# A change to a kernel

A Trainium2 kernel in raw Bass for eight cores. Each change is traced through the code before it is run; then its result is given, and at the end why.

## The inputs

The reference program's inputs, by name, type and shape, before any split over the cores:

~~~text
x: float32 [16, 56, 56, 384]
L0_conv_w_h: float32 [384, 384]
L0_conv_b_h: float32 [384]
L0_conv_w_c: float32 [384, 384]
L0_conv_b_c: float32 [384]
L0_conv_w_r1: float32 [384, 96]
L0_conv_b_r1: float32 [96]
L0_conv_w_r2: float32 [96, 1152]
L0_conv_b_r2: float32 [1152]
L0_conv_w_p: float32 [384, 384]
L0_conv_b_p: float32 [384]
~~~

## The kernel

This version passes the check below. Parts that the changes do not touch are left out, as marked.

~~~python
import numpy as np
import concourse.bass as bass
from concourse import mybir
from contextlib import ExitStack
WINDOW_W, WINDOW_C = 5, 20
LOW, HIGH = WINDOW_C // 2, WINDOW_C - WINDOW_C // 2 - 1
SHIFT_PERIOD = 8
SHIFTS = (-2, -1, 0, 1, 2, 1, 0, -1)
MOVED = tuple(r for r in range(SHIFT_PERIOD) if SHIFTS[r])
STILL = tuple(r for r in range(SHIFT_PERIOD) if not SHIFTS[r])
GROUPS = 32
EPS = 1e-5
TINY = 2.0 ** -63
P = 128
CORES = 8
ERF_TOP = (-2.72614225801306e-10, 2.77068142495902e-08, -2.10102402082508e-06, -5.69250639462346e-05,
           -7.34990630326855e-04, -2.95459980854025e-03, -1.60960333262415e-02)
ERF_LOW = (0.0, 0.0, -1.45660718464996e-05, -2.13374055278905e-04, -1.68282697438203e-03,
           -7.37332916720468e-03, -1.42647390514189e-02)
def geometry(shape):
    B, H, W, C = shape
    g = dict(B=B, H=H, W=W, C=C, KT=C // P, NPX=H * W, ROWS=8)
    g["PITCH"] = W + 2
    g["CHUNKS"] = H // g["ROWS"]
    g["CPX"] = g["ROWS"] * W
    return g
def edge_rows(C):
    KT, rows, at = C // P, [], 0
    for k in range(KT - 1):
        rows.append((k, P - LOW, LOW, at))
        at += LOW
    for k in range(1, KT):
        rows.append((k, 0, HIGH, at))
        at += HIGH
    return rows, at
def channel_slabs(C):
    KT, each = C // P, P // SHIFT_PERIOD
    def block(t, r):
        return [t * P + q * SHIFT_PERIOD + r for q in range(each)]
    last = [block(KT - 1, r) for r in MOVED]
    more = SHIFT_PERIOD - len(MOVED)
    slabs = [sum([block(t, r) for r in MOVED] + last[more * t:more * (t + 1)], []) for t in range(KT - 1)]
    rest = sum(last[more * (KT - 1):], [])
    return slabs, rest, [c for c in range(C) if c % SHIFT_PERIOD in STILL]
def constant_blob(g):
    C, KT, W, H = g["C"], g["KT"], g["W"], g["H"]
    blobs, at = ([], []), {}
    def put(name, a, blob=0):
        full = np.zeros((P, a.shape[1]), np.float32)
        full[:a.shape[0]] = a
        n = sum(b.shape[1] for b in blobs[blob])
        blobs[blob].append(full)
        at[name] = (n, n + a.shape[1])
# ... lines 54 to 70 left out
        edge = np.zeros((P, P))
# ... lines 72 to 93 left out
    def __init__(self, eng, sem, per_image, image):
        self.eng, self.sem, self.per, self.base, self.k = eng, sem, per_image, per_image * image, 0
    def __call__(self, ins):
        self.k += 1
        ins.then_inc(self.sem, 1)
    def settle(self):
        self.eng.wait_ge(self.sem, self.base + self.k)
    def then(self, ins):
        self(ins)
        self.settle()
    def end(self):
        assert self.k == self.per, (self.k, self.per)
def build(nc, g, at, xP, whT, whsT, wcT, w_p, w_r1, w_r2, vecs, blob, ones, outP):
    f32, f16, bf16 = mybir.dt.float32, mybir.dt.float16, mybir.dt.bfloat16
    ALU, ACT, AX = mybir.AluOpType, mybir.ActivationFunctionType, mybir.AxisListType
    B, H, W, C, KT, NPX = (g[k] for k in ("B", "H", "W", "C", "KT", "NPX"))
    ROWS, CHUNKS, CPX, PITCH = (g[k] for k in ("ROWS", "CHUNKS", "CPX", "PITCH"))
    assert B == 2
    CQ = w_r1.shape[1]
    BANK = 512
    HALO = 2 * W
    SLAB = ROWS * PITCH
    LEAD = WINDOW_W
    ROW = LEAD + SLAB
    WS = 64.0
    GM = KT * CHUNKS
    NF = 2 * KT
    SLOT = (0, 1, 2, 0, 1, 2, 1)
    SLOTS = 3
    USES = [SLOT.count(s) for s in range(SLOTS)]
    slabs, rest, still = channel_slabs(C)
    FULL, REST = len(slabs), len(rest)
    REST_K = 3 * REST
    NH = FULL * P + REST_K
    EACH = P // SHIFT_PERIOD
    STILL_AT, STILL_STEP = STILL[0], STILL[1] - STILL[0]
    XG0, XG1, XH, XA = 14, 14, 12, 10
    READS = ((0, 1, 2, 3, 4, 5, 6), (6, 5, 4, 0, 1, 2, 3))
    STAGED = (4, 5, 6)
    END = CHUNKS - 1
    LAST = CHUNKS * B - 1
    WIDE = END - 1
    EDGES, EDGE_N = edge_rows(C)
    LOWROW = P // 2
    EDGE_K = LOWROW + EDGE_N
# ... lines 139 to 141 left out
    with ctx:
        def sb(name, shape, dt=f32):
            return ctx.enter_context(nc.sbuf_tensor(name, shape, dt))
        def sem(name):
            return ctx.enter_context(nc.semaphore(name))
# ... lines 147 to 150 left out
        def part_of_arena(name):
            a = 0
            for other, n in parts.items():
                if other == name:
                    return arena[:, a:a + n]
                a += n
# ... lines 157 to 181 left out
        edge = sb("edge", [P, 2, 2, SLAB])
        def ratio_rows(flat):
            return flat.rearrange("p (t n) -> p t n", t=KT)
# ... lines 185 to 237 left out
        ps_md = ctx.enter_context(nc.psum_tensor("ps_md", [P, 4, BANK], f32))
        ps_nums = ctx.enter_context(nc.psum_tensor("ps_nums", [P, KT, BANK], f32))
# ... lines 240 to 243 left out
        ps_p = ctx.enter_context(nc.psum_tensor("ps_p", [P, BANK], f32))
        fold_ps = [*ps_num, *ps_den]
        spare_edge = sh[:, :, :, :].rearrange("p s k n -> p (s k n)")
        E_N = 2 * SLAB
        second = ratio_rows(spare_edge[:, 4 * E_N:4 * E_N + 2 * KT * ROW].bitcast(f32))
        def squares(done):
            return second if done >= CHUNKS and (done - CHUNKS) % 2 == 0 else xq
        def squares_last(done):
            return max((d + 1 for d in range(done) if squares(d) is squares(done)), default=0)
        buffers = [(sums[:, b, :, :, :], edge[:, b, :, :]) for b in range(2)]
        for b in range(2):
            a, e = (b + 1) * 2 * SLAB, b * 2 * E_N
            buffers.append((hl[:, :, :, a:a + 2 * SLAB].bitcast(f32).rearrange("p t q n -> p q t n"),
                            spare_edge[:, e:e + 2 * E_N].bitcast(f32).rearrange("p (q n) -> p q n", q=2)))
        def buffer(done):
            if done < CHUNKS:
                return buffers[2 if done == END else done % 2]
            return buffers[(3, 0, 1, 2)[(done - CHUNKS) % 4]]
        def window_sums(done):
            return buffer(done)[0][:, 0, :, :] if done < CHUNKS else image1_sums[done - CHUNKS]
        def last_use(done):
            return max((d for d in range(done) if buffer(d)[0] is buffer(done)[0]), default=None)
        def lent(t, start, n, parts=P):
            return x1_flat[0:parts, t * NPX + start:t * NPX + start + n]
        def by_tile(a):
            return a.rearrange("p (t n) -> p t n", t=KT)
        wh_in, wp_in = (by_tile(lent(n, 0, KT * C)) for n in range(2))
        wr1 = by_tile(lent(0, 2 * KT * C, KT * CQ))
        def k(name, parts=P):
            a, b = at[name]
            return cst[0:parts, a:b]
        def k16(name):
            a, b = at[name]
            return one16[:, a:b]
# ... lines 278 to 284 left out
        def rows_of(a, lead):
            return a[:, lead:lead + SLAB].rearrange("p (r w) -> p r w", w=PITCH)[:, :, 0:W]
        def high(a):
            return a.bitcast(bf16).rearrange("p (n h) -> p n h", h=2)[:, :, 1]
        def windows(a):
            return a.rearrange("p (r w) -> p r w", w=PITCH)[:, :, WINDOW_W // 2:WINDOW_W // 2 + W]
        def shifted(eng, slot, times):
            eng.wait_ge(s_sh[slot], 16 * len(MOVES) * times)
            eng.wait_ge(s_shr[slot], 16 * len(REST_MOVES) * times)
        def folded(c):
            return (REST_K if c == FULL else P), (KT + c if c < KT else c - KT)
        def staged(img, d):
            return img > 0 and d in STAGED
        def x_chunk(img, d, part):
            if staged(img, d):
                return stg[:, STAGED.index(d), :, part, :]
            return hl[:, :, part, HALO + d * CPX:HALO + (d + 1) * CPX]
        def x_loaded(img, c):
            return xin[:, c % 2, :, :] if img else first_x[c]
        def x1_rows(kt, c):
            return rows_of(x1[:, c, kt, :], LEAD)
        def ratio_tile(done, n):
            return rows_of(ratio(done)[:, n, :], LEAD)
        def ratio_all(done):
            return ratio(done)[:, :, LEAD:ROW].rearrange("p t (r w) -> p t r w", w=PITCH)[:, :, :, 0:W]
        def all_pixels(banks):
            return banks[:, :, 0:CPX].rearrange("p t (r w) -> p t r w", w=W)
        def pixels(bank):
            return bank.rearrange("p (r w) -> p r w", w=W)
        def ratio(done):
            return ratios[done % len(ratios)]
# ... lines 316 to 363 left out
        s_g = sem("gates_ready")
        s_gh = sem("gated_high_written")
        s_gl = sem("gated_low_written")
        s_gc = sem("w_c_gated")
        s_gz = sem("still_channels_added")
        s_b = sem("bias_product")
        s_br = sem("bias_ready")
        s_f = sem("fold_product")
        s_fd = sem("fold_diagonal")
        s_fh = sem("fold_high")
        s_fl = sem("fold_low")
        s_mm = sem("projected")
        s_yb = sem("mean_taken_off")
        s_me = sem("x1_written")
        s_st1 = sem("x1_stats_written")
        s_stc = sem("staged_copied")
        s_x1z = sem("x1_pads_cleared")
        s_rz = sem("ratio_pads_cleared")
        s_s = [sem(f"sums_written{b}") for b in range(B)]
        s_fix = sem("cut_sums_completed")
        s_q = sem("squares_written")
        s_qw = sem("square_sums_written")
        s_tap = sem("cut_windows_scaled")
        s_sq = sem("sums_squared")
        s_lo = sem("num_sums_low_written")
        s_e = [sem(f"edges_copied{b}") for b in range(2)]
        s_ep = [sem(f"edges_copied_by_pool{b}") for b in range(2)]
        s_el = sem("edges_low_written")
        s_den = sem("den_ready")
        s_num = sem("num_ready")
        s_ln = sem("log_written")
        s_rec = sem("reciprocal_written")
        s_rat = sem("ratio_written")
        s_st = [sem(f"x1_stored{c}") for c in range(CHUNKS)]
        s_acc = [sem(f"ratio_added{b}") for b in range(len(ratios))]
        s_out = sem("last_out_written")
        s_last = sem("last_out_stored")
        def den_bank(done, n):
            if done == LAST:
                return (ps_m[0], ps_p, ps_m[1])[n][:, 0:CPX]
            return (ps_dens[:, n, :] if done >= WIDE else ps_den[(KT * done + n) % 2])[:, 0:CPX]
        def logged(done, n):
            if done < WIDE:
                return KT * done + n
            return KT * WIDE + done - WIDE + (n if done == LAST else min(n, 1))
        def wait(eng, s, value):
            if value > 0:
                eng.wait_ge(s, value)
        ROUND_READ = ("read:0 read:1 read:2 read:3 read:4 read:5 read:6 moments0 lost norm0 pads hidden gate bias",)
        ROUND_FOLD = ("fold:0 late:5 fold:1 late:6 fold:2 fold:3 fold:4 fold:5",)
        ROUND_FIRST = (
            "project:0.0 keep:0.0 read:0 project:0.1 keep:0.1 project:0.2 keep:0.2 read:1",
            "project:1.0 keep:1.0 read:2 project:1.1 keep:1.1 project:1.2 keep:1.2 window:0@1",
            "project:2.0 keep:2.0 read:3 project:2.1 keep:2.1 project:2.2 keep:2.2 window:1@1",
            "project:3.0 keep:3.0 read:4 project:3.1 keep:3.1 read:5 project:3.2 keep:3.2",
            "project:4.0 keep:4.0 read:6 project:4.1 keep:4.1 moments0 lost project:4.2 keep:4.2",
            "project:5.0 keep:5.0 norm0 project:5.1 keep:5.1 project:5.2 keep:5.2 pads hidden",
            "project:6.0 keep:6.0 gate shift:2 project:6.1 keep:6.1 bias project:6.2 keep:6.2",
        )
        ROUND_BOTH = (
            "staged moments1 fold:0 fold:1 gather norm1 fold:2 fold:3 fold:4 fold:5 clear square:0 fix:0 project:0.0 keep:0.0 "
            "ssq:0 energy:0 project:0.1 keep:0.1 edges:0 low:0 square:1 fix:1 project:0.2 keep:0.2 ssq:1 energy:1 edge:0 "
            "edges:1 low:1 window:0@2 project:1.0 keep:1.0 project:1.1 keep:1.1 project:1.2 keep:1.2 window:1@2",
        ) + tuple(
            f"tile:{c}.0 tile:{c}.1 tile:{c}.2 window:{c + 2} fix:{c + 2} square:{c + 2} quotient:{c}.0 quotient:{c}.1 "
            f"quotient:{c}.2 edge:{c + 1} project:{c + 2}.0 keep:{c + 2}.0 project:{c + 2}.1 keep:{c + 2}.1 ssq:{c + 2} energy:{c + 2} "
            f"edges:{c + 2} project:{c + 2}.2 keep:{c + 2}.2 add:{c} low:{c + 2} "
            + (f"window:{c + 2}@2" if c < END - 3 else f"window:{END} fix:{END} square:{END}")
            for c in range(END - 2)) + (
            f"project:{END}.0 keep:{END}.0 energy:{END} project:{END}.1 keep:{END}.1 ssq:{END} window:{END - 1}@2 "
            f"project:{END}.2 keep:{END}.2 edge:{END - 1} edges:{END}",)
        A, Z = END - 2, END - 1
        ROUND_LAST = (
            f"moments1 tile:{A}.0@1 quotient:{A}.0@1 tile:{A}.1@1 gather norm1 fix:0 square:0 quotient:{A}.1@1 "
            f"tile:{A}.2@1 ssq:0 energy:0 edges:0 quotient:{A}.2@1 edge:{END}@1 add:{A}@1 dens:{Z}@1 nums:{Z}@1 square:1 "
            f"logs:{Z}@1 fix:1 window:{END} ratio:{Z}@1 edge:0 ssq:1 energy:1 edges:1 add:{Z}@1 dens:{END}@1 nums:{END}@1 "
            f"logs:{END}@1 ratio:{END}@1 add:{END}@1 fix:2 square:2",
        ) + tuple(f"dens:{c} " + (f"ahead:{END} " if c == END - 1 else "")
                  + f"nums:{c} logs:{c} energy:{c + 2} edge:{c + 1} ssq:{c + 2} edges:{c + 2} ratio:{c} add:{c} "
                  f"fix:{c + 3} square:{c + 3}" for c in range(CHUNKS))
        BY_CHUNK = ("add", "ahead", "low", "square", "window", "fix", "ssq", "energy", "edges", "edge", "tile", "quotient", "dens", "nums", "logs", "ratio")
        def items(words, i):
            for word in " ".join(words).split():
                word, _, img = word.partition("@")
                what, _, at_ = word.partition(":")
                c, _, n = at_.partition(".")
                c, n = int(c or 0), int(n or 0)
                if what not in BY_CHUNK or c < CHUNKS:
                    yield (what, c, n), int(img or i)
        def rounds(do):
            for words, i in ((ROUND_READ, -1), (ROUND_FOLD, 0), (ROUND_FIRST, 0), (ROUND_BOTH, 1), (ROUND_LAST, 2)):
                for it, img in items(words, i):
                    do(it, img)
        BY_POOL = (0, 1, 2, 4)
        LATE = (5, 6)
        LAST_SLAB = [name for name in at if name.startswith("slab")][-1]
        block = ctx.enter_context(nc.Block())
        def shift(eng, i, c, moves, ready):
            same = [d for d in range(CHUNKS) if SLOT[d] == SLOT[c]]
            prev = [d for d in same if d < c]
            if prev:
                eng.wait_ge(s_mm, GM * i + KT * (prev[-1] + 1))
            elif i:
                eng.wait_ge(s_mm, GM * (i - 1) + KT * (same[-1] + 1))
            for place, row, parts, tiles, src_parts in moves:
                a = HALO + c * CPX - SHIFTS[place] * W
                eng.dma_start(sh[row:row + EACH, SLOT[c], parts, 2:2 + CPX],
                              hl[place:P:SHIFT_PERIOD, tiles, src_parts, a:a + CPX]).then_inc(ready[SLOT[c]], 16)
        MOVES, REST_MOVES = [], []
        for j, place in enumerate(MOVED):
            MOVES.append((place, j * EACH, slice(0, 2 * FULL), slice(0, FULL), slice(0, 2)))
            slab, more = divmod(j, SHIFT_PERIOD - len(MOVED))
            if slab < FULL:
                MOVES.append((place, (len(MOVED) + more) * EACH, slice(2 * slab, 2 * slab + 2), FULL, slice(0, 2)))
            else:
                for copy, part in enumerate((0, 0, 1)):
                    REST_MOVES.append((place, copy * REST + more * EACH, 2 * FULL, FULL, part))
        def shifts(eng, what, c, n, i, moves, ready):
            if what == "moments0" and i < 0:
                eng.wait_ge(s_pf, CHUNKS)
                eng.wait_ge(s_pl, len(BY_POOL))
                shift(eng, 0, 1, moves, ready)
            elif what == "pads":
                eng.wait_ge(s_pad, i + 2)
                shift(eng, i + 1, 0, moves, ready)
                if i < 0:
                    shift(eng, 0, 2, moves, ready)
            elif what == "shift":
                eng.wait_ge(s_pf, CHUNKS * (i + 2))
                shift(eng, i + 1, c, moves, ready)
            elif what == "staged":
                shift(eng, i, 1, moves, ready)
            elif what == "project" and n == KT - 1:
                for d in [d for d in range(c + 1, CHUNKS) if SLOT[d] == SLOT[c]][:1]:
                    if i:
                        eng.wait_ge(s_stc, 16 * len(STAGED))
                    shift(eng, i, d, moves, ready)
        def copy_edges(eng, i, c, rows, copied):
            done = CHUNKS * (i - 1) + c
            if i == B:
                eng.wait_ge(s_zero, 3 + 1 + 2)
            elif c == END:
                eng.wait_ge(s_zero, 3 + 1)
            wait(eng, s_el, done - 1)
            eng.wait_ge(s_sq, done + 1)
            eng.wait_ge(s_tap, done + 1)
            for kt, first, count, row in rows:
                eng.dma_start(buffer(done)[1][row:row + count, :, :],
                              buffer(done)[0][first:first + count, :, kt, :]).then_inc(copied[done % 2], 16)
        @block.sync
        def _(sp):
            def load_x(c):
                sp.dma_start(first_x[c], x_v[0, READS[0][c]]).then_inc(s_x0[c], 16)
            def load_w(dst, src, ready):
                sp.dma_start(dst, src.rearrange("(t p) n -> p t n", p=P)).then_inc(ready, 16)
            def load_ones(first, last, ready):
                a, b = at[first][0], at[last][1]
                sp.dma_start(one16[:, a:b].bitcast(f32), ones[:, a // 2:b // 2]).then_inc(ready, 16)
            for c in range(4):
                load_x(c)
            load_w(wh_in, whT, s_w)
            load_w(wr1, w_r1, s_w)
            load_x(4)
            small = at["small"][1]
            sp.dma_start(cst[:, 0:small], blob[:, 0:small]).then_inc(s_const, 16)
            sp.dma_start(vec[:, :], vecs).then_inc(s_vec, 16)
            for c in range(5, CHUNKS):
                load_x(c)
            load_ones("group00", LAST_SLAB, s_one)
            load_w(wc[:, :, :], wcT, s_wc)
            sp.dma_start(wr2, w_r2.rearrange("p (s n) -> p s n", s=3)).then_inc(s_w2, 16)
            load_w(wp_in, w_p, s_wp)
            load_w(wh[:, :, :], whsT, s_ws)
            sp.dma_start(cst[:, small:], blob[:, small:]).then_inc(s_big, 16)
            load_ones("band", f"edge{KT - 1}", s_edge)
            def do(it, i):
                what, c, n = it
                if what == "read" and i >= 0 and c + 2 < CHUNKS:
                    img = i + 1
                    sp.wait_ge(s_pf, CHUNKS * img + c + 1)
                    sp.dma_start(xin[:, c % 2, :, :], x_v[img, READS[img][c + 2]]).then_inc(s_x[c % 2], 16)
                elif what == "fold" and i == 0 and c == NF - 1:
                    sp.wait_ge(s_f, NF)
                    for r in range(2):
# ... lines 548 to 553 left out
                elif what == "edges":
                    copy_edges(sp, i, c, EDGES if i < B else EDGES[0::2], s_e)
                elif what == "ratio" and CHUNKS * (i - 1) + c == LAST:
                    for kt in range(KT):
                        sp.wait_ge(s_out, kt + 1)
                        sp.dma_start(out_v[i - 1, c][:, kt, :],
                                     ratio(CHUNKS * (i - 1) + c)[:, kt, :]).then_inc(s_last, 16)
                elif what == "keep" and n == KT - 1 and (i, c) != (B - 1, CHUNKS - 1):
                    sp.wait_ge(s_me, GM * i + KT * (c + 1))
                    sp.wait_ge(s_x1z, 2)
# ... lines 564 to 566 left out
            for c in range(CHUNKS):
                sp.wait_ge(s_st[c], 16 * (B if c < CHUNKS - 1 else B - 1))
            for b in range(len(ratios)):
                sp.wait_ge(s_acc[b], 16 * len(range(b, CHUNKS * B - 1, len(ratios))))
            sp.wait_ge(s_last, 16 * KT)
        @block.gpsimd
        def _(pool):
            def clear_pads(a, done):
                nc.gpsimd.memset(a[:, :, 0:LEAD], 0.0).then_inc(done, 1)
                nc.gpsimd.memset(a[:, :, LEAD:ROW].rearrange("p m (r w) -> p m r w", w=PITCH)[:, :, :, W:PITCH],
                                 0.0).then_inc(done, 1)
            nc.gpsimd.memset(tinyc[:, :], TINY).then_inc(s_zero, 1)
            nc.gpsimd.memset(xq[:, :, :], 0.0).then_inc(s_zero, 1)
            nc.gpsimd.memset(edge[:, :, :, :], 0.0).then_inc(s_zero, 1)
            def do(it, i):
                what, c, n = it
                if what == "moments1" and i == B:
                    pool.wait_ge(s_mm, GM * B)
                    for free in (second, buffers[3][1]):
                        nc.gpsimd.memset(free, 0.0).then_inc(s_zero, 1)
                elif what == "project" and (i, c, n) == (1, END - 2, 0):
                    pool.wait_ge(s_mm, GM + KT * (END - 2))
                    nc.gpsimd.memset(buffers[2][1], 0.0).then_inc(s_zero, 1)
                elif what == "clear":
                    pool.wait_ge(s_mm, GM)
                    pool.wait_ge(s_f, NF * B)
                    pool.wait_ge(s_stc, 16 * len(STAGED))
                    for r in ratios:
                        clear_pads(r, s_rz)
                elif what == "edges" and i == B:
                    copy_edges(pool, i, c, EDGES[1::2], s_ep)
                elif what == "add" and CHUNKS * (i - 1) + c < LAST:
                    done = CHUNKS * (i - 1) + c
                    pool.wait_ge(s_rat, KT * (done + 1))
                    pool.wait_ge(s_st[c], 16 * i)
                    pool.dma_start(out_v[i - 1, c], ratio(done), accum_op=ALU.add).then_inc(s_acc[done % len(ratios)], 16)
                elif what == "read" and i < 0:
                    if c in BY_POOL:
                        pool.wait_ge(s_hi, c + 1)
                        nc.gpsimd.tensor_tensor(x_chunk(0, READS[0][c], 1), first_x[c], x_chunk(0, READS[0][c], 0),
                                                ALU.subtract).then_inc(s_pl, 1)
                elif what == "gate" and i < 0:
                    pool.wait_ge(s_sR, 3)
                    pool.wait_ge(s_wlo, 1)
                    clear_pads(x1[:, :, :, :].rearrange("p c t n -> p (c t) n"), s_x1z)
                shifts(pool, what, c, n, i, REST_MOVES, s_shr)
            rounds(do)
        def rstd_start(act, s_v, s_l, s_r, var, lnv, rs, i):
            act.wait_ge(s_v, i + 1)
            nc.scalar.activation(lnv[:, :], var[:, :], ACT.Ln).then_inc(s_l, 1)
            act.wait_ge(s_l, i + 1)
            nc.scalar.activation(rs[:, :], lnv[:, :], ACT.Exp, scale=-0.5).then_inc(s_r, 1)
        @block.scalar
        def _(act):
            nc.scalar.preload_act_table_set("natural_log_exp_and_others")
            def branch(s, dst, f):
                act.wait_ge(s_sR, 1 + 2 * s)
                nc.scalar.activation(dst[:, :, :], by_tile(ps_num[s][:, 0:KT * CQ]), ACT.Copy,
                                     scale=f).then_inc(s_rw, 1)
            def do(it, i):
                what, c, n = it
                if what == "norm0":
                    img = i + 1
                    rstd_start(act, s_v0, s_l0, s_r0, var0, lnv0, rs0, img)
                elif what == "pads":
                    img = i + 1
                    act.wait_ge(s_padv, img + 1)
                    if img:
                        act.wait_ge(s_mm, GM * i + KT)
# ... lines 636 to 668 left out
                elif what == "fold":
                    if c < KT:
                        act.wait_ge(s_f, NF * i + c + 1)
                    else:
                        act.wait_ge(s_fd, KT * i + c - KT + 1)
                    n, q = folded(c)
                    nc.scalar.activation(w16[0:n, i, c, 0, :], fold_ps[c % len(fold_ps)][0:n, 0:C], ACT.Copy,
                                         scale=rsw[0:n, q:q + 1]).then_inc(s_fh, 1)
                elif what == "read":
                    img, d = i + 1, READS[i + 1][c]
                    if img:
                        act.wait_ge(s_x[c % 2], 16 * (c // 2 + 1))
                    else:
                        act.wait_ge(s_x0[c], 16)
                    if img and c == 0:
                        act.wait_ge(s_pl, len(BY_POOL))
                        act.wait_ge(s_late, len(LATE))
                        act.wait_ge(s_pf, CHUNKS)
                    if img and not staged(img, d):
                        act.wait_ge(s_mm, GM * i + KT * (d + 1))
                        for e in ((0, 1) if d == 0 else (d + 1,)):
                            nth = sum(1 for f in range(e) if SLOT[f] == SLOT[e])
                            shifted(act, SLOT[e], (USES[SLOT[e]] * i + nth + 1))
                    nc.scalar.copy(x_chunk(img, d, 0), x_loaded(img, c)).then_inc(s_hi, 1)
                    if i < 0 and c == CHUNKS - 1:
                        branch(0, r_h, 2.0)
                elif what == "keep":
                    m = KT * c + n
                    act.wait_ge(s_mm, GM * i + m + 1)
                    if c == 0:
# ... lines 699 to 701 left out
                        act.wait_ge(s_yb, KT * i + n + 1)
                    if n == 0 and i:
                        act.wait_ge(s_st[c], 16)
                    if i:
                        act.wait_ge(s_s[0], KT * c + n + 1)
                        act.wait_ge(s_q, KT * c + n + 1)
                    a = 1 if c == 0 else 0
                    nc.scalar.activation(x1_rows(n, c), pixels(ps_m[m % 2][:, a:a + CPX]), ACT.Identity,
                                         bias=yb[:, n:n + 1], scale=1.0 / WS,
# ... lines 711 to 714 left out
                elif what == "square":
                    done = CHUNKS * (i - 1) + c
                    act.wait_ge(s_c1, XG1 * i)
                    wait(act, s_qw, KT * squares_last(done))
                    if done == CHUNKS:
                        act.wait_ge(s_zero, 3 + 1 + 2)
# ... lines 721 to 734 left out
                elif what == "tile":
# ... lines 736 to 738 left out
                    if n == 0:
                        if done == 0:
                            act.wait_ge(s_rz, len(ratios) * 2)
                        wait(act, s_acc[done % len(ratios)], 16 * (done // len(ratios)))
                    r = ratio_tile(done, n)
                    nc.scalar.activation(r, pixels(den_bank(done, n)), ACT.Ln, bias=tinyc[:, :],
# ... lines 745 to 767 left out
        def newton(step, var, rs, tmp):
            step.then(nc.vector.tensor_tensor(tmp[:, :], rs[:, :], rs[:, :], ALU.mult))
            step.then(nc.vector.scalar_tensor_tensor(tmp[:, :], var[:, :], -0.5, tmp[:, :], ALU.mult, ALU.mult))
            step.then(nc.vector.scalar_tensor_tensor(rs[:, :], tmp[:, :], 1.5, rs[:, :], ALU.add, ALU.mult))
        @block.vector
        def _(dve):
            chains = {}
            def bias_sum():
                dve.wait_ge(s_vec, 16)
                nc.vector.tensor_scalar(bias2[:, :], cols[:, 0, :], 2.0, None, ALU.mult).then_inc(s_sRc, 1)
                dve.wait_ge(s_sRc, 1)
                nc.vector.tensor_tensor(bias2[:, :], bias2[:, :], cols[:, 1, :], ALU.add).then_inc(s_sRc, 1)
            def setup():
                dve.wait_ge(s_sR, 2)
                nc.vector.tensor_tensor(hconst[:, :], hc_ps, br1[:, :], ALU.add).then_inc(s_sRc, 1)
                dve.wait_ge(s_sRc, 3)
            def in_parts(step, mp):
                halves = high(mp[:, :, :, :].rearrange("p t k s -> p (t k s)")).rearrange(
                    "p (t k s) -> p t k s", k=3, s=2)
                step.then(nc.vector.tensor_tensor(mp[:, :, 1, :], mp[:, :, 0, :], halves[:, :, 0, :], ALU.subtract))
                return nc.vector.tensor_tensor(mp[:, :, 2, :], mp[:, :, 1, :], halves[:, :, 1, :], ALU.subtract)
            def joined(step, gs, ps, share):
                step.then(nc.vector.tensor_reduce(gs[:, :, :], ps.rearrange("p m (k s) -> p m s k", s=2), AX.X,
                                                  ALU.add))
                step.then(nc.vector.tensor_scalar(gs[:, :, :], gs[:, :, :], share, None, ALU.mult))
            def moments(step, st, mp, tmp):
                for kt in range(KT):
                    ins = nc.vector.bn_aggr(mp[:, kt, 0, :], st[:, kt, :, :].rearrange("p c s -> p (c s)"))
                step.then(ins)
                step.then(nc.vector.tensor_tensor(tmp[:, 0:KT], mp[:, :, 0, 0], mp[:, :, 0, 0], ALU.mult))
                step.then(nc.vector.tensor_tensor(mp[:, :, 0, 1], mp[:, :, 0, 1], tmp[:, 0:KT], ALU.add))
            def do(it, i):
                what, c, n = it
                if what == "read":
                    img, d, m = i + 1, READS[i + 1][c], CHUNKS * (i + 1) + c
                    src = x_loaded(img, c)
                    if m == CHUNKS - 1:
                        bias_sum()
                    dve.wait_ge(*((s_x[c % 2], 16 * (c // 2 + 1)) if img else (s_x0[c], 16)))
                    for kt in range(KT):
                        ins = nc.vector.bn_stats(st0[:, kt, d, :], src[:, kt, :])
# ... lines 809 to 831 left out
                elif what == "norm0":
                    img = i + 1
                    step = chains["x"]
                    dve.wait_ge(s_g0, img + 1)
                    wait(dve, s_br, img)
                    joined(step, gs0, stat_ps, GROUPS / C)
                    step.then(nc.vector.tensor_tensor(var0[:, :], gs0[:, :, 0], gs0[:, :, 0], ALU.mult))
# ... lines 839 to 841 left out
                    step.then(nc.vector.tensor_tensor(hx[:, 1, :], mp0[:, :, 0, 0], gs0[:, 0:KT, 0], ALU.subtract))
                    nc.vector.tensor_tensor(padv[:, :, 1], gs0[:, :, 0], padv[:, :, 0], ALU.subtract).then_inc(s_padv, 1)
                    step.then(nc.vector.tensor_tensor(hx[:, 0, :], hx[:, 1, :], lost[:, :], ALU.subtract))
                    step.then(nc.vector.scalar_tensor_tensor(hx[:, 0, :], gs0[:, 0:KT, 0], k("lost_share"),
# ... lines 846 to 859 left out
                elif what == "hidden":
# ... lines 861 to 882 left out
                    if i < 0:
                        dve.wait_ge(s_whi, 1)
                        nc.vector.scalar_tensor_tensor(wp16[:, :, 1, :], wp_in, WS, wp16[:, :, 0, :], ALU.mult,
                                                       ALU.subtract).then_inc(s_wlo, 1)
                elif what == "late":
                    dve.wait_ge(s_hi, c + 1)
                    nc.vector.tensor_tensor(x_chunk(0, READS[0][c], 1), first_x[c], x_chunk(0, READS[0][c], 0),
                                            ALU.subtract).then_inc(s_late, 1)
                elif what == "gate":
                    step = Steps(dve, s_ca, XA, i + 1)
# ... lines 893 to 895 left out
                    nc.vector.tensor_tensor(al[:, :, :], al[:, :, :], mx[:, :].unsqueeze(2).to_broadcast([P, KT, 3]),
                                            ALU.subtract).then_inc(s_am, 1)
                    dve.wait_ge(s_ae, i + 2)
                    step(nc.vector.tensor_reduce(sm[:, :], al[:, :, :], AX.X, ALU.add))
# ... lines 900 to 911 left out
                    for kt in range(KT):
                        dve.wait_ge(s_gh, NF * (i + 1) + kt + 1)
                        nc.vector.scalar_tensor_tensor(gated_h[:, kt, 1, :], wh[:, kt, 0:NH], gA[:, kt:kt + 1],
                                                       gated_h[:, kt, 0, :], ALU.mult, ALU.subtract).then_inc(s_gl, 1)
                    for kt in range(KT):
                        dve.wait_ge(s_gc, KT * (i + 1) + kt + 1)
# ... lines 918 to 920 left out
                    for kt in range(KT):
                        dve.wait_ge(s_gh, NF * (i + 1) + KT + kt + 1)
                        nc.vector.tensor_tensor(gated_c[:, kt, 1, :], wcg[:, kt, :], gated_c[:, kt, 0, :],
                                                ALU.subtract).then_inc(s_gl, 1)
                elif what == "bias":
                    dve.wait_ge(s_b, i + 2)
                    wait(dve, s_yb, KT * (i + 1))
                    nc.vector.tensor_reduce(bsum[:, :], b_ps, AX.X, ALU.add).then_inc(s_bs, 1)
                    dve.wait_ge(s_bs, 2 * (i + 1) + 1)
# ... lines 930 to 933 left out
                elif what == "fold":
# ... lines 935 to 943 left out
                    n, q = folded(c)
                    a, b, part = (REST, 2 * REST, 0) if c == FULL else (0, n, 1)
                    nc.vector.scalar_tensor_tensor(w16[a:b, i, c, part, :], m[a:b, 0:C], rsw[a:b, q:q + 1],
                                                   w16[a:b, i, c, 0, :], ALU.mult, ALU.subtract).then_inc(s_fl, 1)
                elif what == "moments1":
                    j = i - 1
# ... lines 950 to 955 left out
                elif what == "norm1":
# ... lines 957 to 960 left out
                    step.then(nc.vector.tensor_tensor(var1[:, :], gs1[:, :, 0], gs1[:, :, 0], ALU.mult))
                    step.then(nc.vector.tensor_tensor(var1[:, :], gs1[:, :, 1], var1[:, :], ALU.subtract))
                    nc.vector.tensor_scalar(var1[:, :], var1[:, :], 0.0, EPS, ALU.max, ALU.add).then_inc(s_v1, 1)
                    dve.wait_ge(s_r1, j + 1)
# ... lines 965 to 972 left out
                elif what == "window":
# ... lines 974 to 985 left out
                    for kt in range(KT):
                        dve.wait_ge(s_me, GM * (i - 1) + KT * c + kt + 1)
                        nc.vector.tensor_tensor_scan(window_sums(done)[:, kt, :], x1[:, c, kt, LEAD:ROW],
                                                     x1[:, c, kt, 0:SLAB], 0.0, ALU.add,
                                                     ALU.subtract).then_inc(s_s[i - 1], 1)
                elif what == "fix":
                    done = CHUNKS * (i - 1) + c
# ... lines 993 to 1000 left out
                elif what == "energy":
                    done = CHUNKS * (i - 1) + c
                    if i == B:
                        dve.wait_ge(s_mm, GM * B)
                        if last_use(done) is not None:
                            dve.wait_ge(s_num, KT * (last_use(done) + 1))
                    for kt in range(KT):
                        dve.wait_ge(s_q, KT * done + kt + 1)
                        nc.vector.tensor_tensor_scan(buffer(done)[0][:, 1, kt, :], squares(done)[:, kt, LEAD:ROW],
                                                     squares(done)[:, kt, 0:SLAB], 0.0, ALU.add,
                                                     ALU.subtract).then_inc(s_qw, 1)
                    dve.wait_ge(s_qw, KT * (done + 1))
                    cut = buffer(done)[0][:, 1, :, :].rearrange("p t (r w) -> p t r w", w=PITCH)
                    for side in range(2):
                        a = WINDOW_W // 2 + side * (W - 2)
                        ins = nc.vector.tensor_tensor(
                            cut[:, :, :, a:a + 2], cut[:, :, :, a:a + 2],
                            k("taps")[:, 2 * side:2 * side + 2].unsqueeze(1).unsqueeze(1).to_broadcast(
                                [P, KT, ROWS, 2]), ALU.mult)
                    ins.then_inc(s_tap, 1)
                elif what == "low":
                    done = CHUNKS * (i - 1) + c
                    dve.wait_ge(s_sq, done + 1)
                    dve.wait_ge(s_fl, NF * B)
                    S = buffer(done)[0][:, 0, :, :].rearrange("p t n -> p (t n)")
                    nc.vector.tensor_tensor(low[done % 2].rearrange("p t n -> p (t n)"), S, high(S),
                                            ALU.subtract).then_inc(s_lo, 1)
                elif what == "edge":
                    done = CHUNKS * (i - 1) + c
                    both = [d for d in range(done % 2, done + 1, 2)]
                    later = [d for d in both if d >= CHUNKS]
                    dve.wait_ge(s_e[done % 2], 16 * (len(EDGES) * (len(both) - len(later)) + len(EDGES[0::2]) * len(later)))
                    wait(dve, s_ep[done % 2], 16 * len(EDGES[1::2]) * len(later))
                    up, down = (buffer(done)[1][a:a + LOWROW, :, :].rearrange("p q n -> p (q n)") for a in (0, LOWROW))
                    nc.vector.tensor_tensor(high(down), up, high(up), ALU.subtract).then_inc(s_el, 1)
                elif what == "quotient":
                    m = KT * (CHUNKS * (i - 1) + c) + n
                    dve.wait_ge(s_num, m + 1)
                    dve.wait_ge(s_rec, m + 1)
                    r = ratio_tile(CHUNKS * (i - 1) + c, n)
                    nc.vector.scalar_tensor_tensor(r, pixels(ps_num[n][:, 0:CPX]), TINY, r, ALU.add,
                                                   ALU.mult).then_inc(s_rat, 1)
                elif what == "ratio":
                    done = CHUNKS * (i - 1) + c
                    if done < LAST:
                        dve.wait_ge(s_num, KT * (done + 1))
                        dve.wait_ge(s_rec, logged(done, KT))
                    for n in range(KT):
                        if done == LAST:
                            dve.wait_ge(s_num, KT * done + n + 1)
                            dve.wait_ge(s_rec, logged(done, n + 1))
                        r = ratio_tile(done, n)
                        nc.vector.scalar_tensor_tensor(r, pixels(ps_num[n][:, 0:CPX]), TINY, r, ALU.add,
                                                       ALU.mult).then_inc(s_rat, 1)
                        if done == LAST:
                            dve.wait_ge(s_rat, KT * done + n + 1)
                            nc.vector.tensor_tensor(r, r, x1_rows(n, c), ALU.add).then_inc(s_out, 1)
            rounds(do)
        @block.tensor
        def _(pe):
            def group_moments(dst, mp, kinds):
                for q, (kind, m) in enumerate((kind, m) for kind in kinds for m in range(KT)):
                    near = [t for t in range(KT) if f"{kind}{t}{m}" in at]
                    for t in near:
                        last = nc.tensor.matmul(dst[:, q, :], k16(f"{kind}{t}{m}"),
                                                high(mp[:, t, :, :].rearrange("p k s -> p (k s)")),
                                                start=(t == near[0]), stop=(t == near[-1]))
                return last
            def branch(s, src):
                for n in range(KT):
                    for t in range(KT):
                        last = nc.tensor.matmul(ps_num[s][:, n * CQ:(n + 1) * CQ], src[:, t, n * P:(n + 1) * P],
                                                wr1[:, t, :], start=(t == 0), stop=(t == KT - 1))
                last.then_inc(s_sR, 1)
            def bank(done, n, q):
                return den_bank(done, n) if q else ps_num[n][:, 0:CPX]
            def own_channels(done, n, q):
                m = KT * done + n
                if done < WIDE and q:
                    wait(pe, s_ln, m - 1)
                elif done < WIDE:
                    wait(pe, s_rat, m - KT + 1)
                S = buffer(done)[0]
                if done < CHUNKS - 1 and q == 0:
                    nc.tensor.matmul(bank(done, n, q), k16("band"), windows(high(S[:, q, n, :])), start=True, stop=False)
                    nc.tensor.matmul(bank(done, n, q), k16("band"), windows(low[done % 2][:, n, :]), start=False,
                                     stop=False)
                else:
                    nc.tensor.matmul(bank(done, n, q), k("band32"), windows(S[:, q, n, :]), start=True, stop=False)
            def near_channels(done, n, q):
                edges = buffer(done)[1]
                nc.tensor.matmul(bank(done, n, q), k16(f"edge{n}")[0:EDGE_K, :], windows(high(edges[0:EDGE_K, q, :])),
                                 start=False, stop=True).then_inc(s_den if q else s_num, 1)
            def keep_busy(times, a):
                for _ in range(times):
                    nc.tensor.matmul(ps_m[0][:, 0:CPX], a[:, 0:P], a[:, P:P + CPX], start=True, stop=True)
            pe.wait_ge(s_w, 16 * 2)
            branch(0, wh_in)
            keep_busy(14, high(x1_flat[:, 0:P + CPX]))
            pe.wait_ge(s_sRc, 2)
            for t in range(KT):
# ... lines 1102 to 1105 left out
            def do(it, i):
# ... lines 1107 to 1116 left out
                elif what == "hidden":
                    pe.wait_ge(s_hx, i + 2)
                    pe.wait_ge(s_rw, 2)
                    for s, r in enumerate((r_h, r_c)):
                        for t in range(KT):
                            last = nc.tensor.matmul(h_ps, r[:, t, :], hx[:, s, t:t + 1],
                                                    start=(s == 0 and t == 0), stop=(s == 1 and t == KT - 1))
                    last.then_inc(s_h, 1)
                    if i < 0:
# ... lines 1126 to 1136 left out
                elif what == "bias":
                    pe.wait_ge(s_wlo, 1)
                    pe.wait_ge(s_ca, XA * (i + 2))
                    for m in range(KT):
                        for t in range(KT):
                            for part in range(2):
                                last = nc.tensor.matmul(b_ps[:, m, :], wp16[:, t, part, m * P:(m + 1) * P], u16[:, t, :],
                                                        start=(t == 0 and part == 0), stop=(t == KT - 1 and part == 1))
                    last.then_inc(s_b, 1)
                elif what == "fold":
                    s, kt = c // KT, c % KT
                    pe.wait_ge(s_wlo, 1)
                    pe.wait_ge(s_gl, NF * i + KT * (s + 1))
                    wait(pe, s_fl, NF * i + max(0, c - len(fold_ps) + 1))
                    left, (rows_n, _) = (gated_h, gated_c)[s], folded(c)
                    terms = [(t, lp, rp) for t in range(KT) for lp, rp in ((0, 0), (0, 1), (1, 0))]
# ... lines 1153 to 1157 left out
                elif what == "project":
                    m = KT * c + n
                    wait(pe, s_me, GM * i + m - 1)
                    if n == 0:
                        nth = sum(1 for e in range(c) if SLOT[e] == SLOT[c])
# ... lines 1163 to 1167 left out
                            pe.wait_ge(s_late, len(LATE))
                        if c == STAGED[0]:
                            wait(pe, s_stc, 16 * len(STAGED) * i)
                    e = 1 if c == 0 else 0
                    a = HALO + c * CPX
                    terms = [(f, wpart, xpart) for f in range(NF) for wpart, xpart in ((0, 0), (1, 0), (0, 1))
                             if f != FULL or wpart == xpart]
                    for t, (f, wpart, xpart) in enumerate(terms):
                        if m == 0 and wpart == xpart:
                            pe.wait_ge(s_fl, NF * i + f + 1)
                        k_rows, _ = folded(f)
                        rhs = (sh[0:k_rows, SLOT[c], 2 * f + xpart, 2 - e:2 + CPX] if f < KT
                               else hl[:, f - KT, xpart, a - e:a + CPX])
                        last = nc.tensor.matmul(ps_m[m % 2][:, 0:CPX + e], w16[0:k_rows, i, f, wpart, n * P:(n + 1) * P],
                                                rhs, start=(t == 0), stop=(t == len(terms) - 1))
                    last.then_inc(s_mm, 1)
                elif what == "tile":
                    done = CHUNKS * (i - 1) + c
                    if n == 0:
                        pe.wait_ge(s_sq, done + 1)
                        pe.wait_ge(s_tap, done + 1)
                        if done < CHUNKS - 1:
                            pe.wait_ge(s_lo, done + 1)
                        if done == 0:
                            pe.wait_ge(s_fl, NF * B)
                            pe.wait_ge(s_big, 16)
                            pe.wait_ge(s_edge, 16)
                        pe.wait_ge(s_el, done + 1)
                    for q in (1, 0):
                        own_channels(done, n, q)
                        near_channels(done, n, q)
                elif what == "dens":
                    done = CHUNKS * (i - 1) + c
                    pe.wait_ge(s_tap, done + 1)
                    if done == WIDE:
                        pe.wait_ge(s_me, GM * B)
                    if done < LAST:
                        pe.wait_ge(s_ln, logged(done, 0))
                        for n in range(KT):
                            own_channels(done, n, 1)
                        pe.wait_ge(s_el, done + 1)
                        for n in range(KT):
                            near_channels(done, n, 1)
                    else:
                        pe.wait_ge(s_el, done + 1)
                        for n in range(KT - 1):
                            near_channels(done, n, 1)
                        pe.wait_ge(s_ln, logged(done, 0))
                        own_channels(done, KT - 1, 1)
                        near_channels(done, KT - 1, 1)
                elif what == "ahead":
                    pe.wait_ge(s_tap, LAST + 1)
                    for n in range(KT - 1):
                        own_channels(LAST, n, 1)
                elif what == "nums":
                    done = CHUNKS * (i - 1) + c
                    pe.wait_ge(s_sq, done + 1)
                    pe.wait_ge(s_rat, KT * done)
                    if done < CHUNKS - 1:
                        pe.wait_ge(s_lo, done + 1)
                    if done == LAST:
                        for n in range(KT):
                            own_channels(done, n, 0)
                            near_channels(done, n, 0)
                    else:
                        for n in range(KT):
                            own_channels(done, n, 0)
                        for n in range(KT):
                            near_channels(done, n, 0)
            rounds(do)
def kernel(x, L0_conv_w_h, L0_conv_b_h, L0_conv_w_c, L0_conv_b_c, L0_conv_w_r1, L0_conv_b_r1, L0_conv_w_r2,
           L0_conv_b_r2, L0_conv_w_p, L0_conv_b_p):
# ... lines 1240 to 1242 left out
    B, H, W, C = x.shape
# ... lines 1244 to 1262 left out
    args = {name: nc.dram_tensor(f"in_{name}", a.shape, mybir.dt.from_np(a.dtype), kind="ExternalInput").ap()
            for name, a in cores[0].items()}
    row = WINDOW_W + g["ROWS"] * g["PITCH"]
    args["outP"] = nc.dram_tensor("out_xP", (per, n, P, KT * row), mybir.dt.float32, kind="ExternalOutput").ap()
    build(nc, g, at, **args)
    arrays = [{f"in_{name}": a for name, a in one.items()} for one in cores]
    done = run_bass_kernel_spmd(nc, arrays, core_ids=list(range(CORES))).results
# ... lines 1270 to 1273 left out
~~~

## The check

Each version is built for the chip and then run in the instruction-level simulator with its race detector on. The run must end, and the outputs must be finite and agree with the reference within bounds. A version can fail by a data race, a semaphore race, a deadlock, NaN or inf, wrong values, a read of memory that it has not written, or a refusal by the build. The simulator fills memory that was never written with NaN and refuses most reads of bytes that still belong to an earlier tile.

## Change 1, to the kernel above

~~~diff
--- before.py
+++ after.py
@@ -398,6 +398,8 @@
         s_acc = [sem(f"ratio_added{b}") for b in range(len(ratios))]
         s_out = sem("last_out_written")
         s_last = sem("last_out_stored")
+        def by_pool(done):
+            return CHUNKS < done < LAST
         def den_bank(done, n):
             if done == LAST:
                 return (ps_m[0], ps_p, ps_m[1])[n][:, 0:CPX]
@@ -605,6 +607,14 @@
                         pool.wait_ge(s_hi, c + 1)
                         nc.gpsimd.tensor_tensor(x_chunk(0, READS[0][c], 1), first_x[c], x_chunk(0, READS[0][c], 0),
                                                 ALU.subtract).then_inc(s_pl, 1)
+                elif what == "edge" and by_pool(CHUNKS * (i - 1) + c):
+                    done = CHUNKS * (i - 1) + c
+                    both = [d for d in range(done % 2, done + 1, 2)]
+                    later = [d for d in both if d >= CHUNKS]
+                    pool.wait_ge(s_e[done % 2], 16 * (len(EDGES) * (len(both) - len(later)) + len(EDGES[0::2]) * len(later)))
+                    wait(pool, s_ep[done % 2], 16 * len(EDGES[1::2]) * len(later))
+                    up, down = (buffer(done)[1][a:a + LOWROW, :, :].rearrange("p q n -> p (q n)") for a in (0, LOWROW))
+                    nc.gpsimd.tensor_tensor(high(down), up, high(up), ALU.subtract).then_inc(s_el, 1)
                 elif what == "gate" and i < 0:
                     pool.wait_ge(s_sR, 3)
                     pool.wait_ge(s_wlo, 1)
@@ -1025,7 +1035,7 @@
                     S = buffer(done)[0][:, 0, :, :].rearrange("p t n -> p (t n)")
                     nc.vector.tensor_tensor(low[done % 2].rearrange("p t n -> p (t n)"), S, high(S),
                                             ALU.subtract).then_inc(s_lo, 1)
-                elif what == "edge":
+                elif what == "edge" and not by_pool(CHUNKS * (i - 1) + c):
                     done = CHUNKS * (i - 1) + c
                     both = [d for d in range(done % 2, done + 1, 2)]
                     later = [d for d in both if d >= CHUNKS]
~~~

### Trace

1. The hunks in order.
- Hunk 1 adds `by_pool(done)`, true for `CHUNKS < done < LAST`.
- Hunk 2 adds a Pool branch for `edge`. It waits on `s_e` and `s_ep`, reads rows 0–63 of `buffer(done)[1]`, writes the high halves of rows 64–127, and increments `s_el`.
- Hunk 3 keeps the DVE `edge` branch only where `by_pool` is false.

2. Numbers. `SLOT` has seven entries, so CHUNKS = 7, END = 6 and LAST = 13. Pool takes done 8, 9, 10, 11 and 12. DVE keeps 0–7 and 13. The names differ only in engine, and `elif` lets exactly one engine run each done. The total on `s_el` stays 14.

3. Operands. The tensors are SBUF views, fp32 and strided bf16, with no PSUM, so the ban on Pool in PSUM is not met. Input starts at partition 0 and output at 64. The Trainium skill gives each Q7 core its own 16 partitions; it does not say whether a `tensor_tensor` may shift partitions, so this stays a small residue.

4. Are the bytes Pool reads written? Rows up to `EDGE_N` come from `copy_edges`, and Pool waits the same `s_e`/`s_ep` sums. For done 8, `both` is [0,2,4,6,8] and `later` is [8], the sum DVE used. The zero rows come from the memsets. `copy_edges` at i == B waits `s_zero` >= 6 before its DMAs, so the later `s_e` wait carries that completion across cores too. This closes.

5. Buffer reuse. Done 12 reuses buffers[0], last used by 8. DVE `energy` waits `s_num` for `last_use`, then `s_tap` gates the copies, and the copies gate Pool. PE's old reads therefore precede Pool's write. For the readers, PE's wait on `s_el` >= done+1 must mean this very increment, which depends on the order between the two incrementing engines.

6. First handover, DVE 7 to Pool 8. Can Pool's increment for 8 come first? Copy 8 waits `eng.wait_ge(s_tap, done + 1)`, i.e. 9. DVE runs `edge:0` before `energy:1` in ROUND_LAST, so done 7's subtract stands ahead of the tap instruction in DVE's strict FIFO. The tap increment follows the done-7 increment, and Pool 8 follows the tap through the copies. Closed. SP's wait `s_el` >= 8 for copy 9 cannot be met early.

7. Middle, done 10. Pool's increments are all from one engine, issued in order 8..12. Copy 10 waits `s_el` >= 9, done 8's increment. Between 9 and 11 no DVE increment exists, so counts are unambiguous.

8. Deadlock? Pool meets edge 12 after `add:3` (done 10), which waits `s_rat` >= 33. DVE's `ratio:3` needs nums 10, needing `s_el` >= 11, already given by Pool's edge 10. Then Pool's edge 12 needs copy 12, which needs `s_el` >= 11. DVE edge 13 needs copy 13, which needs 12. No cycle forms.

9. Second handover, Pool 12 to DVE 13. DVE edge 13 waits `s_e[1]` and `s_ep[1]`, the odd semaphores. Edge 12 is gated by the even ones. Copy 13 waits `wait(eng, s_el, done - 1)`, i.e. 12, which covers edges 0..11 and not 12. `s_tap` >= 14 comes from `energy:6`, which does not wait for Pool's edge 12. The preceding DVE `ratio:4` (done 11) needs near channels of 11, hence `s_el` >= 12 again.

10. Does anything else order it? Pool issues its share of copy 13 after edge 12 in program order, and DVE 13 waits `s_ep[1]` for it. But no wait on edge 12's completion stands before that DMA. By the Trainium skill (GPSIMD Engine Reference), completion gates whatever waits on the instruction's semaphore, and does not hold back the next Pool instruction. Issue order alone gives no completion order here.

11. Consequence. With `s_el` at 12, DVE's edge 13 may raise it to 13 while Pool's edge 12 is unfinished. PE's `dens:5` wait, `s_el` >= 13, can then be met by either increment. It goes on to read buffers[0]'s low rows, which Pool may still be writing. Before the change both increments came from DVE's FIFO.

12. Weighing. The 7-to-8 handover is closed by `s_tap`; the 12-to-13 handover has only a Pool issue-order link. The semaphore ambiguity is met at the wait, ahead of the data race that follows from it. The forecast is a semaphore race on `s_el`; the doubt is whether the detector accepts Pool's compute-then-DMA order as completion.

Verdict before the run: it fails with a semaphore race (chance of passing: 34 in 100).

### Result

The version failed with a semaphore race.

~~~text
SemaphoreRace: DVE (I-2100) increments semaphore 189:edges_low_written from 13 to 14 and is not ordered after PE (I-3473)'s wait for it >= 13, which can be met by Pool (I-611) (incremented it to 13) and also by this update: on hardware the wait may pass after either.
~~~

## Trying a fix

Step 11 found it: Pool's I-611 is edge 12, raising `s_el` to 13; DVE's I-2100 is edge 13, raising it to 14; PE's I-3473 is `dens:5`. DVE must wait for all 13 earlier counts before edge 13. Step 6 already closes 7-to-8.

~~~diff
--- before.py
+++ after.py
@@ -1042,4 +1042,5 @@
                     dve.wait_ge(s_e[done % 2], 16 * (len(EDGES) * (len(both) - len(later)) + len(EDGES[0::2]) * len(later)))
                     wait(dve, s_ep[done % 2], 16 * len(EDGES[1::2]) * len(later))
+                    wait(dve, s_el, done)
                     up, down = (buffer(done)[1][a:a + LOWROW, :, :].rearrange("p q n -> p (q n)") for a in (0, LOWROW))
                     nc.vector.tensor_tensor(high(down), up, high(up), ALU.subtract).then_inc(s_el, 1)
~~~

DVE's edge 13 now follows increments 0 to 12, so it cannot stand in for Pool's edge 12. Edges 1 to 7 only wait on earlier DVE edges. Pool's edge 12 needs copy 12 and, through `add:3`, `ratio:3`, all of which come before DVE's edge 13, so no cycle appears. Counts stay at 14. The remaining risk is a data race that the reported stop hid, or a value problem in Pool's output. Chance of passing: 88 in 100.

The patched version passed the check.

The run confirms that `wait(dve, s_el, done)` clears the reported race and builds no deadlock; the patched version was not run on a chip. It cures the fault: DVE's thirteenth-count ambiguity is gone while Pool keeps all five edge steps. It gives up the overlap of DVE's edge 13 with Pool's edge 12. For done 1 to 7 the line repeats DVE's own order.

## Why change 1 failed

The deciding rule is that of a wait for at least a count: an increment that it did not count is safe if it is ordered after the wait, or after the increments that the wait counted. DVE's edge 13 was ordered after neither, since only Pool's issue order led from edge 12 to it.

In the passing kernel all 14 increments came from DVE, a strict FIFO, so each followed those before it.

The harm behind the early count would be that PE reads the low parts in rows 64 to 101 of `buffers[0]`'s edge tensor while Pool is still writing them. That needs Pool's edge 12 to be still running when its share of copy 13, issued behind it, has landed; it was not run on a chip.

The trace in hindsight. Steps 9 to 11 decided it. Recounting the waits 9, 11, 12 and 13, the 33 on `s_rat` and the buffer reuse 8 to 12 agrees with the code.

The open doubt of step 12, whether the detector takes Pool's compute-then-DMA order as completion, is settled: it does not. Step 3's residue about Pool shifting partitions raised no complaint in the patched version, in the simulator only. The data race that step 11 expects behind the early count is closed there too, since DVE's edge 13 waits for Pool's edge 12 and PE's wait for 13 then includes it.

To carry over. When some instructions that raise one counting semaphore move to another engine, check at every handover that the next engine's increment is ordered after the completion of the previous engine's increments, or else after the waits that count those; Pool's issue order does not count as completion. Check both directions, since here 7 to 8 was ordered and 12 to 13 was not.
